# A change to a kernel

A Trainium2 kernel in Tile for eight cores. Each change is traced through the code before it is run; then its result is given, and at the end why.

## The kernel

This version passes the check below. Parts that the changes do not touch are left out, as marked.

~~~python
import numpy as np
import concourse.bass as bass
import concourse.tile as tile
from concourse import mybir
from concourse.kernels.custom_comms.mesh import tile_mesh_allgather_device
BF = mybir.dt.bfloat16
F32 = mybir.dt.float32
AF = mybir.ActivationFunctionType
OP = mybir.AluOpType
AX = mybir.AxisListType
GROUPS = [list(range(8))]
NT = 19
NC = 146
L = 16
WARM = 24
# ... lines 16 to 21 stand in the diff
def kernel(tc, ins, outs):
    nc = tc.nc
    out = outs[0]
    V, S, G, PE, SY = nc.vector, nc.scalar, nc.gpsimd, nc.tensor, nc.sync
    from contextlib import ExitStack
    es = ExitStack()
    cst = es.enter_context(tc.sbuf_pool(name="cst", bufs=1))
    gw = es.enter_context(tc.sbuf_pool(name="gw", bufs=2))
    prc_x = ExitStack()
    prc = prc_x.enter_context(tc.sbuf_pool(name="prc", bufs=1))
# ... lines 32 to 38 stand in the diff
    def T(shape, dt=BF, name=None):
        pool = late[0] if name in TML else prp if name in TMP else prc if name in TMC or name.startswith("x3_") else cst
        return pool.tile(shape, dt, name=name)
    import ml_dtypes
    ident_np = np.eye(128, dtype=np.float32)
    ident_d = nc.inline_tensor(ident_np.astype(ml_dtypes.bfloat16), name="k_ident")
    mask_np = np.zeros((2, 128, 2), dtype=np.float32)
    mask_np[1, :, 0] = 1.0
    mask_np[0, :, 1] = 1.0
    mask_d = nc.inline_tensor(mask_np, name="k_mask")
    ident = T([128, 128], name="ident")
    bas_b = T([128, 2, 3], name="bas_b")
    wsp = T([128, 2, 768], name="wsp")
    wba = T([128, 2, 256], name="wba")
    S.dma_start(out=bas_b[:], in_=ins["L0_tok_bases"].rearrange("(t p) k -> p t k", p=128))
    S.dma_start(out=ident[:], in_=ident_d[:, :])
    S.dma_start(out=wsp[:], in_=ins["L0_tok_W_spline"].rearrange("(t p) k -> p t k", p=128))
    S.dma_start(out=wba[:], in_=ins["L0_tok_W_base"].rearrange("(t p) k -> p t k", p=128))
    pid = SY.partition_id()
    half = pid % 2
    x = ins["x"][0].rearrange("c h w -> c (h w)").rearrange("(t p) n -> p t n", p=128)
    xr = T([128, 2, 2080], name="xr")
# ... lines 61 to 70 stand in the diff
    G.dma_start(out=gpre[:], in_=ins["L0_attn_g_pre"].rearrange("(t p) -> p t", p=128))
    htx = T([128, 2, 256], name="htx")
    txt = ins["txt"][0]
    SY.dma_start(out=htx[:], in_=txt[bass.ds(half * 256, 256), :].rearrange("(u p) e -> p u e", p=128))
    hx = T([64, 256], name="hx")
    SY.dma_start(out=hx[32:64, :], in_=txt[224:256, :])
    memk = T([128, 4], name="memk")
    SY.dma_start(out=memk[:], in_=ins["L0_attn_mem_kv"][0].rearrange("h d n -> (h d) n"))
    memv = T([128, 4], name="memv")
    SY.dma_start(out=memv[:], in_=ins["L0_attn_mem_kv"][1].rearrange("h d n -> (h d) n"))
    mask = T([128, 2], F32, name="mask")
    SY.dma_start(out=mask[:], in_=mask_d[bass.ds(half, 1), :, :].rearrange("o p k -> (o p) k"))
    wout = T([128, 256], name="wout")
    SY.dma_start(out=wout[:], in_=ins["L0_attn_w_out"][:, :])
    gout = T([128, 256], name="gout")
    SY.dma_start(out=gout[:], in_=ins["L0_attn_g_out"][:].partition_broadcast(128))
    bout = T([128, 256], name="bout")
    SY.dma_start(out=bout[:], in_=ins["L0_attn_b_out"][:].partition_broadcast(128))
    wih_n = T([128, 8, 256], name="wih_n")
    SY.dma_start(out=wih_n[:], in_=ins["L0_ffn_W_ih"].rearrange("(t p) k -> p t k", p=128))
    whh_n = T([128, 8, 256], name="whh_n")
    SY.dma_start(out=whh_n[:], in_=ins["L0_ffn_W_hh"].rearrange("(t p) k -> p t k", p=128))
    bihh = T([128, 2, 8], name="bihh")
    SY.dma_start(out=bihh[:, 0, :], in_=ins["L0_ffn_b_ih"].rearrange("(t p) -> p t", p=128))
    SY.dma_start(out=bihh[:, 1, :], in_=ins["L0_ffn_b_hh"].rearrange("(t p) -> p t", p=128))
    wl = T([128, 2, 2], name="wl")
    for l in range(2):
        SY.dma_start(out=wl[:, l, :], in_=ins["L0_ffn_W_lin"][l].rearrange("(t p) -> p t", p=128))
    bl = T([128, 2], name="bl")
    SY.dma_start(out=bl[:], in_=ins["L0_ffn_b_lin"][:].partition_broadcast(128))
# ... lines 101 to 116 stand in the diff
        return ps.tile(shape, dt, name=tag, tag=tag, bufs=bufs)
    def keep_warm(n):
# ... lines 119 to 127 stand in the diff
            k, ct = kk // 2, kk % 2
            for et in range(2):
                if k < 3:
                    src = wsp[:, et, ct * 384:(ct + 1) * 384].rearrange("p (c k) -> p k c", k=3)[:, k, :]
                else:
# ... lines 133 to 149 stand in the diff
    xnT = T([128, 2, NT * 128], name="xnT")
    kmx = T([128, 10], F32, name="kmx")
# ... lines 152 to 435 stand in the diff
            for u in range(2):
                for ct in range(2):
                    (S.copy if ct else V.tensor_copy)(out=x3T[:, :, ct, 132 + 8 * u:140 + 8 * u],
                                                      in_=pt[:, u, ct, :].rearrange("p (c s) -> p s c", s=16))
        else:
            for ct in range(2):
# ... lines 442 to 480 stand in the diff
        S.activation(X[g][:, 0].rearrange("p t c -> p (t c)"), gp[g][:, 0:2 * w], AF.Tanh)
        sgt = gw.tile([128, 3, 2, w], BF, name=f"sgt{g}")
        ng = 2 if k < XONLY - 1 else 3
        S.activation(sgt[:, 0:ng].rearrange("p j t c -> p (j t c)"), gp[g][:, 2 * w:(2 + 2 * ng) * w], AF.Sigmoid)
        return sgt
    def product(k, g, sgt):
        a, b = GCOL[g]
        tt_ = gw.tile([128, 2, 2, b - a], BF, name=f"tt{g}")
        V.tensor_tensor(tt_[:], sgt[:, 0:2], X[g][:], OP.mult)
        return tt_
    def state(k, g, tt_):
        a, b = GCOL[g]
        X[g] = new_x(g)
        V.tensor_tensor(X[g][:, 1], tt_[:, 0], tt_[:, 1], OP.add)
    def hidden(k, g, sgt):
        d, s = steps[k]
        a, b = GCOL[g]
        th = gw.tile([128, 2, b - a], BF, name=f"th{g}")
        S.activation(th[:], X[g][:, 1], AF.Tanh)
        if k >= WARM:
            hn = Hs[:, s, :, a:b]
        elif k == WARM - 1:
            hn = h0s[:, :, a:b]
        else:
            hn = gw.tile([128, 2, b - a], BF, name=f"h{g}")[:]
        V.tensor_tensor(hn, sgt[:, 2], th[:], OP.mult)
        if k == WARM - 1:
            if g == 0:
                V.tensor_scalar(h0s[:, :, 0:1], h0s[:, :, 0:1], mask[:, 0:1], None, OP.mult)
                V.tensor_scalar(X[g][:, 1, :, 0:1], X[g][:, 1, :, 0:1], mask[:, 0:1], None, OP.mult)
            G.tensor_copy(out=c0s[:, :, a:b], in_=X[g][:, 1])
        if k == WARM + 15:
            G.tensor_copy(out=c1s[:, :, a:b], in_=X[g][:, 1])
        hprev[g] = hn
    def cell(k, g):
        sgt = gates(k, g)
        tt_ = product(k, g, sgt)
        state(k, g, tt_)
        if k >= XONLY - 1:
            hidden(k, g, sgt)
    late_h = [None]
    def slot(k, g):
        xpart(k, g)
        hpart(k, g)
        sgt = gates(k, g)
        tt_ = product(k, g, sgt)
        if late_h[0] is not None:
            hidden(*late_h[0])
        state(k, g, tt_)
        late_h[0] = (k, g, sgt)
    def flush():
        hidden(*late_h[0])
        late_h[0] = None
    def account(s):
        dl = lp.tile([128, NC], F32, name="ct", bufs=2)
        for ct in range(2):
            PE.matmul(dl[:], wlr[:, ct, :], Hs[:, s, ct, :], start=ct == 0, stop=ct == 1)
        w = gw.tile([128, 2, NC], BF, name="w")
        V.scalar_tensor_tensor(w[:], dl[:].unsqueeze(1).to_broadcast([128, 2, NC]), thr[:, 0:1], Hs[:, s], OP.is_gt, OP.mult)
        G.tensor_tensor(Ss[:, s + 1], Ss[:, s], w[:], OP.add)
    def partial(t, a, extra=None):
        ob = lp.tile([128, 256], F32, name="co", bufs=3)
        for ct in range(2):
            dst = ob[:, ct * 128:(ct + 1) * 128]
            for i in range(3):
                PE.matmul(dst, a[ct][i], dg[:, i, ct, :], start=ct == 0 and i == 0, stop=False, skip_group_check=True)
            if extra is not None:
                PE.matmul(dst, extra[ct], ident[:], start=False, stop=False, skip_group_check=True)
        V.tensor_tensor(op[:, t, :], ob[:], h2[:, t, :], OP.add)
# ... lines 550 to 575 stand in the diff
    evo = evp.tile([128, 8, 18 * 256], BF, name="evo")
    Hs = T([128, 16, 2, NC], name="Hs")
    Ss = T([128, 17, 2, NC], name="Ss")
    G.memset(Ss[:, 0], 0.0)
    c1s = T([128, 2, NC], name="c1s")
    op = T([128, 18, 256], name="op")
    ev2 = T([128, 8, 260], F32, name="ev2")
    pay2 = T([128, 260], F32, name="pay2")
    cc_x = ExitStack()
    cc = cc_x.enter_context(tc.collective(replica_groups=GROUPS, shared_outs=[evo[:], ev2[:]], sems=6))
    incs = {}
    def send(q, dst, src):
        incs[q] = (cc.remote_dma_broadcast_einops(dst, src, remote_sem=cc.sems[q], repeat="R p f -> S p R f"), dst)
    def send_tiles(q, a, b):
        send(q, evo[:, :, a * 256:b * 256], op[:, a:b, :].rearrange("p t e -> p (t e)"))
    with tc.manual_schedule(engines=MAN):
        for k in range(WARM, K):
            s = steps[k][1]
            for g in range(NG):
                slot(k, g)
# ... lines 596 to 608 left out
    for ct in range(2):
# ... lines 610 to 612 left out
    V.tensor_copy(out=pay2[:, 256:258], in_=ce[:, :, 0, 128])
    V.tensor_copy(out=pay2[:, 258:260], in_=ce[:, :, 1, 16])
# ... lines 615 to 619 left out
    for ct in range(2):
        V.tensor_scalar(kx[:, ct], ce[:, ct, 1, 0:16].unsqueeze(2).to_broadcast([128, 16, 16]), fmb[:, ct:ct + 1], None, OP.mult)
        for i, src in enumerate((Hs[:, :, ct, 130:146], Ss[:, 0:16, ct, 130:146], Ss[:, 1:17, ct, 130:146])):
# ... lines 623 to 636 left out
    V.tensor_copy(out=car[:, :, 1, 0, :], in_=tt[:, :, 0, 0, :])
# ... lines 638 to 651 left out
        V.tensor_copy(out=kb[:, r, 1], in_=ksr[:, r, 1, :].unsqueeze(2).to_broadcast([128, 2, 128]))
# ... lines 653 to 655 left out
        S.copy(out=kT[:, r, :], in_=kp2[:])
# ... lines 657 to 663 left out
        S.dma_start(out=out[b, 4096 + hf * 256:4096 + (hf + 1) * 256, :].rearrange("(u p) e -> p u e", p=128), in_=tv)
    es.close()
~~~

## The check

Each version is built for the chip and then run in the instruction-level simulator with its race detector on. The run must end, and the outputs must be finite and agree with the reference within bounds. A version can fail by a data race, a semaphore race, a deadlock, NaN or inf, wrong values, a read of memory that it has not written, or a refusal by the build. The simulator fills memory that was never written with NaN and refuses most reads of bytes that still belong to an earlier tile. Tile gives a tile its slot at its first write; tiles of one tag take their slots in the order in which the code first writes them, while other ready work may be reordered; a deadlock over slots is found when the kernel is built.

## Change 1, to the kernel above

~~~diff
--- before.py
+++ after.py
@@ -16,6 +16,13 @@
 XONLY = 8
 GATE = (4, 5, 0, 1, 2, 3, 6, 7)
 GCOL = ((0, 49), (49, 98), (98, 146))
+QT0 = 45.0
+BT0 = 48.5
+CT0 = 67.5
+CTS = (0, 2.2, 3.6, 7.0, 10.6, 14.2, 17.8, 22.5, 27.5, 32.5)
+XTS = (10.3, 11.8, 13.8, 15.3, 17.4, 18.9, 21.0, 22.5)
+HT0 = 24.7
+SLOT = 0.87
 def input_shard_spec():
     b = ("core_a", "core_b")
     return {"x": (b, None, None, None), "txt": (b, None, None)}
@@ -32,7 +39,7 @@
     pre = ExitStack()
     prp = pre.enter_context(tc.sbuf_pool(name="prp", bufs=1))
     TMP = {"xr", "wsp", "wba", "wqkv_n", "htx", "hx", "wih_n", "whh_n", "wt", "sg", "sgb", "xnT", "vv", "ek", "sgh",
-           "wih_p", "gout", "gout16", "bd", "wr", "ma", "bout", "wout", "hb"}
+           "wih_p", "gout", "gout16", "bd", "tba", "tb2", "wr", "ma", "bout", "wout", "hb"}
     TMC = {"hy", "qT", "mcat", "n2", "mv2"}
     TML = {"Hs", "Ss", "op", "ev2", "pay2", "ce", "oneb", "kx", "htt", "car", "tot", "kb", "kT", "c1s"}
     late = []
@@ -61,10 +68,9 @@
     SY.dma_start(out=xr[:, 0, 32:2080], in_=x[:, 0, bass.ds(half * 2048, 2048)])
     SY.dma_start(out=xr[:, :, 0:32], in_=x[:, :, bass.ds((1 - half) * 2048 + 2016, 32)])
     SY.dma_start(out=xr[:, 1, 32:2080], in_=x[:, 1, bass.ds(half * 2048, 2048)])
-    tbias = T([128, 256], name="tbias")
-    G.memset(tbias[:], 0.0)
-    G.dma_start(out=tbias[0:1, :], in_=ins["L0_tok_b_spline"][None, :])
-    G.dma_start(out=tbias[1:2, :], in_=ins["L0_tok_b_base"][None, :])
+    tba = T([128, 2, 256], name="tba")
+    G.dma_start(out=tba[:, 0, :], in_=ins["L0_tok_b_spline"][:].partition_broadcast(128))
+    G.dma_start(out=tba[:, 1, :], in_=ins["L0_tok_b_base"][:].partition_broadcast(128))
     wqkv_n = T([128, 2, 384], name="wqkv_n")
     G.dma_start(out=wqkv_n[:], in_=ins["L0_attn_w_qkv"].rearrange("(t p) k -> p t k", p=128))
     gpre = T([128, 2], name="gpre")
@@ -101,16 +107,23 @@
     att = T([128, 2, 2], name="att")
     SY.dma_start(out=att[:, 0, :], in_=ins["L0_ffn_fw_att"][0].rearrange("(t p) -> p t", p=128))
     SY.dma_start(out=att[:, 1, :], in_=ins["L0_ffn_bw_att"][0].rearrange("(t p) -> p t", p=128))
-    bas = T([128, 2, 3], F32, name="bas")
-    V.tensor_copy(out=bas[:], in_=bas_b[:])
+    plan = []
+    def at(t, fn, *a):
+        plan.append((t, len(plan), fn, a))
     ones = T([128, 128], name="ones")
     V.memset(ones[:], 1.0)
     zero = T([128, 512], name="zero")
-    G.memset(zero[:], 0.0)
+    V.memset(zero[:], 0.0)
     onec = T([128, 1], name="onec")
     V.memset(onec[:], 1.0)
     nhalf = T([128, 8], F32, name="nhalf")
-    G.memset(nhalf[:], -0.5)
+    V.memset(nhalf[:], -0.5)
+    mv = T([128, NT + 1, 2], F32, name="mv")
+    bd = T([128, 3, 128], name="bd")
+    V.memset(bd[:], 0.0)
+    tb2 = T([128, 256], F32, name="tb2")
+    at(17.6, lambda: V.tensor_tensor(tb2[:], tba[:, 0, :], tba[:, 1, :], OP.add))
+    bas = T([128, 2, 3], F32, name="bas")
     psx = ExitStack()
     ps = psx.enter_context(tc.psum_pool(name="ps", bufs=1))
     def P(tag, shape, bufs, dt=F32):
@@ -119,9 +132,10 @@
         wz = P("cx", [128, 512], 1)
         for i in range(n):
             PE.matmul(wz[:], zero[:, 0:128], zero[:], start=True, stop=True, skip_group_check=True)
-    keep_warm(16)
+    at(10.0, keep_warm, 18)
+    at(13.0, lambda: V.tensor_copy(out=bas[:], in_=bas_b[:]))
     wt = T([128, 8, 256], name="wt")
-    for q in range(4):
+    def prep_wt(q):
         pt = P("pt", [128, 2, 256], 2, BF)
         for i in range(2):
             kk = q * 2 + i
@@ -133,17 +147,19 @@
                     src = wba[:, et, ct * 128:(ct + 1) * 128]
                 PE.transpose(pt[:, i, et * 128:(et + 1) * 128], src, ident[:])
         V.tensor_copy(out=wt[:, q * 2:(q + 1) * 2, :], in_=pt[:])
+    for q in range(4):
+        at(16.0 + 0.5 * q, prep_wt, q)
     wr = T([128, 2, 384], name="wr")
     gpre32 = T([128, 2], F32, name="gpre32")
-    V.tensor_copy(out=gpre32[:], in_=gpre[:])
-    for ct in range(2):
-        V.tensor_scalar(wr[:, ct, 0:128], wqkv_n[:, ct, 0:128], gpre32[:, ct:ct + 1], None, OP.mult)
-        V.tensor_scalar(wr[:, ct, 128:256], wqkv_n[:, ct, 256:384], gpre32[:, ct:ct + 1], None, OP.mult)
-        V.tensor_scalar(wr[:, ct, 256:384], wqkv_n[:, ct, 128:256], gpre32[:, ct:ct + 1], None, OP.mult)
+    def prep_wr():
+        V.tensor_copy(out=gpre32[:], in_=gpre[:])
+        for ct in range(2):
+            V.tensor_scalar(wr[:, ct, 0:128], wqkv_n[:, ct, 0:128], gpre32[:, ct:ct + 1], None, OP.mult)
+            V.tensor_scalar(wr[:, ct, 128:256], wqkv_n[:, ct, 256:384], gpre32[:, ct:ct + 1], None, OP.mult)
+            V.tensor_scalar(wr[:, ct, 256:384], wqkv_n[:, ct, 128:256], gpre32[:, ct:ct + 1], None, OP.mult)
+    at(19.0, prep_wr)
     sg = T([128, 8, 16, 130], name="sg")
     xv = xr[:].rearrange("p t (c s) -> p t s c", s=16)
-    mv = T([128, NT + 1, 2], F32, name="mv")
-    V.memset(mv[:], 1.0)
     hsc = T([128, 2, NT + 1], F32, name="hsc")
     hb = T([128, NT, 256], name="hb")
     hy = T([128, NT, 256], name="hy")
@@ -152,284 +168,389 @@
     qT = T([128, NT * 128], name="qT")
     vv = T([128, NT, 128], name="vv")
     wk = pre.enter_context(tc.sbuf_pool(name="wk", bufs=4))
+    hrc = {t: hb[:, t, :] for t in range(16)}
+    hrc.update({16: htx[:, 0, :], 17: htx[:, 1, :], 18: hx[:, :]})
     def rows(t):
         return 64 if t == 18 else 128
-    last_pow = [None]
-    def ln_pair(tiles, hsrc):
-        n = len(tiles)
-        t0 = tiles[0]
-        r = rows(t0)
-        for i, t in enumerate(tiles):
-            st = wk.tile([128, 6], F32, name="st", bufs=8)
-            V.bn_stats(out=st[:r, :], in_=hsrc[i])
-            V.bn_aggr(out=mv[:r, t, :], in_=st[:r, :])
+    def bases(a, b):
+        for ct in range(2):
+            sgb = wk.tile([128, 2, 130], BF, name="sgb")
+            S.activation(sgb[:], xv[:, ct, a:b, :], AF.Sigmoid)
+            G.tensor_tensor(sg[:, 6 + ct, a:b, :], sgb[:], xv[:, ct, a:b, :], OP.mult)
+            for k in range(3):
+                S.activation(sg[:, k * 2 + ct, a:b, :], xv[:, ct, a:b, :], AF.Sigmoid, scale=bas[:, ct, k:k + 1])
+    st = {}
+    def tok_tile(dst, lhs):
+        for kk in range(8):
+            PE.matmul(dst, lhs(kk), wt[:, kk, :], start=kk == 0, stop=kk == 7)
+    def tok(p):
+        hp = P("hp", [128, 2, 256], 2)
+        for i in range(2):
+            tok_tile(hp[:, i, :], lambda kk: sg[:, kk, 2 * p + i, 2:130])
+        st["hp", p] = hp
+    def tok_out(p):
+        V.tensor_tensor(hb[:, 2 * p:2 * p + 2, :], st.pop(("hp", p))[:], tb2[:].unsqueeze(1).to_broadcast([128, 2, 256]), OP.add)
+    sgh = T([128, 8, 32], name="sgh")
+    def halo_gather():
+        G.tensor_copy(out=sgh[:].rearrange("p k (j s) -> p k s j", j=2), in_=sg[:, :, :, 0:2])
+    def halo_tok():
+        hp = P("hp", [128, 2, 256], 2)
+        tok_tile(hp[0:32, 0, :], lambda kk: sgh[:, kk, :])
+        st["hp", "h"] = hp
+    def halo_out():
+        V.tensor_tensor(hx[0:32, :], st.pop(("hp", "h"))[0:32, 0, :], tb2[0:32, :], OP.add)
+    def ln_stats(tiles):
+        n, t0, r = len(tiles), tiles[0], rows(tiles[0])
+        for t in tiles:
+            s6 = wk.tile([128, 6], F32, name="st", bufs=8)
+            V.bn_stats(out=s6[:r, :], in_=hrc[t])
+            V.bn_aggr(out=mv[:r, t, :], in_=s6[:r, :])
         tmp = wk.tile([128, 2, 2], F32, name="tmp")
         V.tensor_scalar(tmp[:r, 0, 0:n], mv[:r, t0:t0 + n, 1], 1e-5, None, OP.add)
         V.tensor_scalar(tmp[:r, 1, 0:n], mv[:r, t0:t0 + n, 1], 1e-30, None, OP.max)
+        st["tmp", t0] = tmp
+    def ln_pow(tiles):
+        n, t0, r = len(tiles), tiles[0], rows(tiles[0])
         pw = wk.tile([128, 2, 2], F32, name="pw")
-        last_pow[0] = G.tensor_tensor(pw[:r, :, 0:n], tmp[:r, :, 0:n], nhalf[:r, 0:4].rearrange("p (a b) -> p a b", b=2)[:, :, 0:n], OP.pow)
+        G.tensor_tensor(pw[:r, :, 0:n], st.pop(("tmp", t0))[:r, :, 0:n],
+                        nhalf[:r, 0:4].rearrange("p (a b) -> p a b", b=2)[:, :, 0:n], OP.pow)
+        st["pw", t0] = pw
+    def ln_apply(tiles):
+        n, t0, r = len(tiles), tiles[0], rows(tiles[0])
+        pw = st.pop(("pw", t0))
         s2 = wk.tile([128, 2], F32, name="s2")
         V.scalar_tensor_tensor(s2[:r, 0:n], pw[:r, 0, 0:n], 1.6e13, pw[:r, 1, 0:n], OP.mult, OP.min)
+        xs = []
         V.tensor_scalar(hsc[:r, 0, t0:t0 + n], pw[:r, 0, 0:n], 1.0, None, OP.add)
         V.scalar_tensor_tensor(hsc[:r, 1, t0:t0 + n], mv[:r, t0:t0 + n, 0], -1.0, pw[:r, 0, 0:n], OP.mult, OP.mult)
-        pt = P("pt", [128, 2, 2, 128], 2, BF)
         for i, t in enumerate(tiles):
             xn = wk.tile([128, 256], BF, name="xn", bufs=4)
-            V.tensor_scalar(xn[:r, :], hsrc[i], mv[:r, t, 0:1], s2[:r, i:i + 1], OP.subtract, OP.mult)
+            V.tensor_scalar(xn[:r, :], hrc[t], mv[:r, t, 0:1], s2[:r, i:i + 1], OP.subtract, OP.mult)
+            xs.append(xn)
+        st["xn", t0] = xs
+    def ln_tr(tiles):
+        t0, r = tiles[0], rows(tiles[0])
+        pt = P("pt", [128, 2, 2, 128], 2, BF)
+        for i, xn in enumerate(st.pop(("xn", t0))):
             for ct in range(2):
                 PE.transpose(pt[:, ct, i, 0:r], xn[:r, ct * 128:(ct + 1) * 128], ident[:r, :r])
-        w = r * n
-        S.copy(out=xnT[:, :, t0 * 128:t0 * 128 + w], in_=pt[:].rearrange("p t i c -> p t (i c)")[:, :, 0:w])
-    def kmax_pair(g, t0):
+        st["pt", t0] = pt
+    def ln_out(tiles, on_act):
+        t0, r = tiles[0], rows(tiles[0])
+        w = r * len(tiles)
+        (S.copy if on_act else V.tensor_copy)(out=xnT[:, :, t0 * 128:t0 * 128 + w],
+                                              in_=st.pop(("pt", t0))[:].rearrange("p t i c -> p t (i c)")[:, :, 0:w])
+    def kmax_mm(p):
         kp = P("kp", [128, 256], 1)
         for ct in range(2):
-            PE.matmul(kp[:], wr[:, ct, 256:384], xnT[:, ct, t0 * 128:t0 * 128 + 256], start=ct == 0, stop=ct == 1)
-        V.tensor_reduce(out=kmx[:, g:g + 1], in_=kp[:], axis=AX.X, op=OP.max)
-    qn_ = [0]
-    def q_pair(tiles):
-        qn_[0] += 1
-        t0 = tiles[0]
-        n = len(tiles)
-        r = rows(t0)
-        qv = P(("qq", "qv")[qn_[0] % 2], [128, 2, 128], 1)
-        for i, t in enumerate(tiles):
+            PE.matmul(kp[:], wr[:, ct, 256:384], xnT[:, ct, p * 256:p * 256 + 256], start=ct == 0, stop=ct == 1)
+        st["kp", p] = kp
+    def kmax(p):
+        V.tensor_reduce(out=kmx[:, p:p + 1], in_=st.pop(("kp", p))[:], axis=AX.X, op=OP.max)
+    def hy_tile(t):
+        r = rows(t)
+        S.activation(hy[:r, t, :], hrc[t], AF.Identity, bias=hsc[:r, 1, t:t + 1], scale=hsc[:r, 0, t:t + 1])
+    def ln_at(t, tiles, on_act, p=None):
+        at(t, ln_stats, tiles)
+        at(t + 1.1, ln_pow, tiles)
+        at(t + 2.2, ln_apply, tiles)
+        at(t + 3.1, ln_tr, tiles)
+        at(t + 3.7, ln_out, tiles, on_act)
+        if p is not None:
+            at(t + 4.3, kmax_mm, p)
+            at(t + 4.8, kmax, p)
+    for p in range(8):
+        at(15.0 + 2.85 * p, bases, 2 * p, 2 * p + 2)
+        b0 = 19.4 + 2.9 * p
+        at(b0, tok, p)
+        at(b0 + 2.7, tok_out, p)
+        ln_at(b0 + 3.3, [2 * p, 2 * p + 1], p >= 6, p)
+    ln_at(17.0, [16, 17], False, 8)
+    at(42.0, halo_gather)
+    at(44.0, halo_tok)
+    at(44.8, halo_out)
+    ln_at(45.4, [18], True)
+    for i, t in enumerate((16, 17, 8, 9, 0, 1, 2, 3, 4, 5, 6, 7, 10, 11, 12, 13, 18, 14, 15)):
+        at(40.0 + 0.95 * i, hy_tile, t)
+    def q_mm(i, tiles):
+        r = rows(tiles[0])
+        qv = P(("qq", "qv")[i % 2], [128, 2, 256], 1)
+        for j, t in enumerate(tiles):
             for ct in range(2):
-                PE.matmul(qv[:r, i, :], xnT[:, ct, t * 128:t * 128 + r], wr[:, ct, 0:128], start=ct == 0, stop=ct == 1)
+                PE.matmul(qv[:r, j, 0:128], xnT[:, ct, t * 128:t * 128 + r], wr[:, ct, 0:128], start=ct == 0, stop=ct == 1)
+        st["q", i] = qv
+    def q_max(i, tiles):
+        n, r = len(tiles), rows(tiles[0])
         qm = wk.tile([128, 8], F32, name="qm")
-        qsrc = qv[:r, 0:n, :].rearrange("p i (h d) -> p i h d", d=32)
+        qsrc = st["q", i][:r, 0:n, 0:128].rearrange("p i (h d) -> p i h d", d=32)
         V.tensor_reduce(out=qm[:r, 0:4 * n].rearrange("p (i h) -> p i h", h=4), in_=qsrc, axis=AX.X, op=OP.max)
         qs = wk.tile([128, 2, 4, 32], BF, name="qs")
         V.tensor_tensor(qs[:r, 0:n], qsrc,
                         qm[:r, 0:4 * n].rearrange("p (i h) -> p i h", h=4).unsqueeze(3).to_broadcast([r, n, 4, 32]), OP.subtract)
+        st["q", i] = qs
+    def q_exp(i, tiles):
+        n, r = len(tiles), rows(tiles[0])
         eq = wk.tile([128, 2, 4, 32], BF, name="eq")
-        S.activation(eq[:r, 0:n], qs[:r, 0:n], AF.Exp)
+        S.activation(eq[:r, 0:n], st["q", i][:r, 0:n], AF.Exp)
+        st["q", i] = eq
+    def q_sum(i, tiles):
+        n, r = len(tiles), rows(tiles[0])
         qsum = wk.tile([128, 8], F32, name="qsum")
-        V.tensor_reduce(out=qsum[:r, 0:4 * n], in_=eq[:r, 0:n].rearrange("p i h d -> p (i h) d"), axis=AX.X, op=OP.add)
+        V.tensor_reduce(out=qsum[:r, 0:4 * n], in_=st["q", i][:r, 0:n].rearrange("p i h d -> p (i h) d"), axis=AX.X, op=OP.add)
         qrec = wk.tile([128, 8], F32, name="qrec")
         V.reciprocal(qrec[:r, 0:4 * n], qsum[:r, 0:4 * n])
+        st["qr", i] = qrec
+    def q_norm(i, tiles):
+        n, r = len(tiles), rows(tiles[0])
         qn = wk.tile([128, 2, 128], BF, name="qn")
-        G.tensor_tensor(qn[:r, 0:n].rearrange("p i (h d) -> p (i h) d", d=32), eq[:r, 0:n].rearrange("p i h d -> p (i h) d"),
-                        qrec[:r, 0:4 * n].unsqueeze(2).to_broadcast([r, 4 * n, 32]), OP.mult)
-        qtp = P(("kp", "cx")[qn_[0] % 2], [128, 256], 1, BF)
-        for i, t in enumerate(tiles):
-            PE.transpose(qtp[:, i * 128:i * 128 + r], qn[:r, i, :], ident[:r, :r])
-        w = r * n
-        S.copy(out=qT[:, t0 * 128:t0 * 128 + w], in_=qtp[:, 0:w])
-    def hy_pair(tiles, hsrc):
+        G.tensor_tensor(qn[:r, 0:n].rearrange("p i (h d) -> p (i h) d", d=32), st["q", i][:r, 0:n].rearrange("p i h d -> p (i h) d"),
+                        st.pop(("qr", i))[:r, 0:4 * n].unsqueeze(2).to_broadcast([r, 4 * n, 32]), OP.mult)
+        st["q", i] = qn
+    def q_tr(i, tiles):
+        r = rows(tiles[0])
+        qtp = P("pt", [128, 256], 2, BF)
+        for j, t in enumerate(tiles):
+            PE.transpose(qtp[:, j * 128:j * 128 + r], st["q", i][:r, j, :], ident[:r, :r])
+        st["q", i] = qtp
+    def q_out(i, tiles):
         t0 = tiles[0]
-        n = len(tiles)
-        r = rows(t0)
-        for i, t in enumerate(tiles):
-            S.activation(hy[:r, t, :], hsrc[i], AF.Identity, bias=hsc[:r, 1, t:t + 1], scale=hsc[:r, 0, t:t + 1])
-    def tok_tile(dst, lhs):
-        r = dst.shape[0]
-        for kk in range(8):
-            PE.matmul(dst, lhs(kk), wt[:, kk, :], start=kk == 0, stop=False)
-        PE.matmul(dst, ones[:, 0:r], tbias[:], start=False, stop=True)
-    def bases(a, b):
-        for ct in range(2):
-            sgb = wk.tile([128, 4, 130], BF, name="sgb")
-            S.activation(sgb[:, 0:b - a], xv[:, ct, a:b, :], AF.Sigmoid)
-            G.tensor_tensor(sg[:, 6 + ct, a:b, :], sgb[:, 0:b - a], xv[:, ct, a:b, :], OP.mult)
-            for k in range(3):
-                S.activation(sg[:, k * 2 + ct, a:b, :], xv[:, ct, a:b, :], AF.Sigmoid, scale=bas[:, ct, k:k + 1])
-    hrc = {t: hb[:, t, :] for t in range(16)}
-    hrc.update({16: htx[:, 0, :], 17: htx[:, 1, :], 18: hx[:, :]})
-    for a, b in ((0, 2), (2, 4), (4, 8), (8, 12), (12, 16)):
-        bases(a, b)
-    for g in range(4):
-        if g == 1:
-            ln_pair([16, 17], [hrc[16], hrc[17]])
-            kmax_pair(8, 16)
-        for pr in (2 * g, 2 * g + 1):
-            t0 = 2 * pr
-            hp = P(("hp", "hp", "qv")[pr % 3], [128, 2, 256], (2, 2, 1)[pr % 3])
-            for i in range(2):
-                tok_tile(hp[:, i, :], lambda kk: sg[:, kk, t0 + i, 2:130])
-            (V.tensor_copy if g < 2 else S.copy)(out=hb[:, t0:t0 + 2, :], in_=hp[:])
-            ln_pair([t0, t0 + 1], [hb[:, t0, :], hb[:, t0 + 1, :]])
-            kmax_pair(pr, t0)
-            if g >= 2:
-                hy_pair([t0, t0 + 1], [hrc[t0], hrc[t0 + 1]])
-    wz = P("cx", [128, 512], 1)
-    for i in range(16):
-        PE.matmul(wz[:, 0:256], zero[:, 0:128], xnT[:, 1, 12 * 128:14 * 128], start=True, stop=True, skip_group_check=True)
+        w = rows(t0) * len(tiles)
+        S.copy(out=qT[:, t0 * 128:t0 * 128 + w], in_=st.pop(("q", i))[:, 0:w])
+    for i, tiles in enumerate([[16, 17], [8, 9], [10, 11], [0, 1], [2, 3], [4, 5], [6, 7], [12, 13], [18], [14, 15]]):
+        b0 = QT0 + 1.3 * i
+        for dt_, fn in ((0, q_mm), (0.5, q_max), (1.3, q_exp), (1.75, q_sum), (2.35, q_norm), (3.1, q_tr), (3.5, q_out)):
+            at(b0 + dt_, fn, i, tiles)
     m3 = T([128, 3], F32, name="m3")
     s3 = T([128, 3], F32, name="s3")
     nm3 = T([128, 2], F32, name="nm3")
-    V.tensor_reduce(out=m3[:, 2:3], in_=memk[:], axis=AX.X, op=OP.max)
-    V.tensor_scalar(nm3[:, 0:1], m3[:, 2:3], -1.0, None, OP.mult)
     ekm = T([128, 4], name="ekm")
-    S.activation(ekm[:], memk[:], AF.Exp, bias=nm3[:, 0:1])
-    V.tensor_reduce(out=s3[:, 2:3], in_=ekm[:], axis=AX.X, op=OP.add)
-    mt = P("pt", [4, 2, 128], 2, BF)
-    PE.transpose(mt[:, 0, :], ekm[:], ident[:])
-    PE.transpose(mt[:, 1, :], memv[:], ident[:])
     mts = T([4, 2, 128], name="mts")
-    V.tensor_copy(out=mts[:], in_=mt[:])
-    cm = P("kp", [128, 128], 1)
-    PE.matmul(cm[:], mts[:, 1, :], mts[:, 0, :], start=True, stop=True)
-    bd = T([128, 3, 128], name="bd")
-    V.memset(bd[:], 0.0)
-    for h in range(4):
-        sl = slice(32 * h, 32 * h + 32)
-        V.tensor_copy(out=bd[sl, 2, sl], in_=cm[sl, sl])
     gout16 = T([128, 256], F32, name="gout16")
-    V.tensor_scalar(gout16[:], gout[:], 16.0, None, OP.mult)
+    def mem_a():
+        V.tensor_reduce(out=m3[:, 2:3], in_=memk[:], axis=AX.X, op=OP.max)
+        V.tensor_scalar(nm3[:, 0:1], m3[:, 2:3], -1.0, None, OP.mult)
+        V.tensor_scalar(gout16[:], gout[:], 16.0, None, OP.mult)
+    def mem_b():
+        S.activation(ekm[:], memk[:], AF.Exp, bias=nm3[:, 0:1])
+    def mem_c():
+        V.tensor_reduce(out=s3[:, 2:3], in_=ekm[:], axis=AX.X, op=OP.add)
+        mt = P("pt", [4, 2, 128], 2, BF)
+        PE.transpose(mt[:, 0, :], ekm[:], ident[:])
+        PE.transpose(mt[:, 1, :], memv[:], ident[:])
+        st["mt"] = mt
+    def mem_d():
+        V.tensor_copy(out=mts[:], in_=st.pop("mt")[:])
+    def mem_e():
+        cm = P("kp", [128, 128], 1)
+        PE.matmul(cm[:], mts[:, 1, :], mts[:, 0, :], start=True, stop=True)
+        st["cm"] = cm
+    def mem_f():
+        cm = st.pop("cm")
+        for h in range(4):
+            sl = slice(32 * h, 32 * h + 32)
+            V.tensor_copy(out=bd[sl, 2, sl], in_=cm[sl, sl])
+    for t, fn in ((57.0, mem_a), (57.4, mem_b), (58.0, mem_c), (58.7, mem_d), (59.4, mem_e), (60.0, mem_f)):
+        at(t, fn)
     pay = T([128, 34], F32, name="pay")
     mneg = T([128, 1], name="mneg")
-    V.tensor_reduce(out=mneg[:], in_=kmx[:, 0:9], axis=AX.X, op=OP.max, negate=True)
-    V.tensor_scalar(pay[:, 32:33], mneg[:], -1.0, None, OP.mult)
     mdg = T([128, 128], name="mdg")
     mneg32 = T([128, 1], F32, name="mneg32")
-    V.tensor_copy(out=mneg32[:], in_=mneg[:])
-    V.tensor_scalar(mdg[:], ident[:], mneg32[:], None, OP.mult)
     ek = T([128, 18, 128], name="ek")
-    cx = P("cx", [128, 130], 1)
-    for pr in range(9):
-        t0 = 2 * pr
-        kv = P(("hp", "hp", "qv")[pr % 3], [128, 2, 256], (2, 2, 1)[pr % 3])
+    ev1 = T([128, 8, 34], F32, name="ev1")
+    def warm_b():
+        wz = P("cx", [128, 512], 1)
+        for i in range(10):
+            PE.matmul(wz[:, 0:256], zero[:, 0:128], xnT[:, 1, 12 * 128:14 * 128], start=True, stop=True, skip_group_check=True)
+    def k_max():
+        V.tensor_reduce(out=mneg[:], in_=kmx[:, 0:9], axis=AX.X, op=OP.max, negate=True)
+        V.tensor_copy(out=mneg32[:], in_=mneg[:])
+        V.tensor_scalar(mdg[:], ident[:], mneg32[:], None, OP.mult)
+        V.tensor_scalar(pay[:, 32:33], mneg[:], -1.0, None, OP.mult)
+        st["cx"] = P("cx", [128, 130], 1)
+    def kv_mm(p):
+        kv = P("hp", [128, 2, 256], 2)
         for i in range(2):
-            t = t0 + i
+            t = 2 * p + i
             for ct in range(2):
                 PE.matmul(kv[:, i, :], xnT[:, ct, t * 128:(t + 1) * 128], wr[:, ct, 128:384],
                           start=i == 0 and ct == 0, stop=False, skip_group_check=True)
             PE.matmul(kv[:, i, 128:256], ones[:], mdg[:], start=False, stop=i == 1, skip_group_check=True)
-        S.activation(ek[:, t0:t0 + 2, :], kv[:, :, 128:256], AF.Exp)
-        S.copy(out=vv[:, t0:t0 + 2, :], in_=kv[:, :, 0:128])
-        for t in (t0, t0 + 1):
+        st["kv", p] = kv
+    def kv_act(p):
+        kv = st.pop(("kv", p))
+        S.activation(ek[:, 2 * p:2 * p + 2, :], kv[:, :, 128:256], AF.Exp)
+        V.tensor_copy(out=vv[:, 2 * p:2 * p + 2, :], in_=kv[:, :, 0:128])
+    def ctx_mm(p):
+        cx = st["cx"]
+        for t in (2 * p, 2 * p + 1):
             PE.matmul(cx[:, 0:128], vv[:, t, :], ek[:, t, :], start=t == 0, stop=t == 17, skip_group_check=True)
             PE.matmul(cx[:, 128:129], ek[:, t, :], onec[:], start=False, stop=t == 17, skip_group_check=True)
-    for h in range(4):
-        sl = slice(32 * h, 32 * h + 32)
-        V.tensor_copy(out=pay[sl, 0:32], in_=cx[sl, sl])
-    V.tensor_copy(out=pay[:, 33:34], in_=cx[:, 128:129])
-    ev1 = T([128, 8, 34], F32, name="ev1")
-    tile_mesh_allgather_device(tc, ev1[:], pay[:], "R p f -> S p R f", replica_groups=GROUPS)
+    def ctx_out():
+        cx = st.pop("cx")
+        for h in range(4):
+            sl = slice(32 * h, 32 * h + 32)
+            V.tensor_copy(out=pay[sl, 0:32], in_=cx[sl, sl])
+        V.tensor_copy(out=pay[:, 33:34], in_=cx[:, 128:129])
+        tile_mesh_allgather_device(tc, ev1[:], pay[:], "R p f -> S p R f", replica_groups=GROUPS)
+    at(BT0 - 4.0, warm_b)
+    at(BT0, k_max)
+    for p in range(9):
+        b0 = BT0 + 0.6 + 0.88 * p
+        at(b0, kv_mm, p)
+        at(b0 + 1.0, kv_act, p)
+        at(b0 + 2.0, ctx_mm, p)
+    at(BT0 + 0.6 + 0.88 * 8 + 2.6, ctx_out)
     bsum = T([128, 8], F32, name="bsum")
-    V.tensor_tensor(bsum[:], bihh[:, 0, :], bihh[:, 1, :], OP.add)
     wih_p = T([128, 8, 256], name="wih_p")
     w0c = T([128, 8], F32, name="w0c")
-    V.tensor_copy(out=w0c[:], in_=wih_n[:, :, 0])
-    for j in range(0, 8, 2):
-      with tc.issue_after(last_pow[0].ins):
-        G.tensor_tensor(wih_p[:, j:j + 2, :], wih_n[:, j:j + 2, :], w0c[:, j:j + 2].unsqueeze(2).to_broadcast([128, 2, 256]), OP.subtract)
-    V.tensor_copy(out=wih_p[:, :, 0], in_=bsum[:])
     wihT = T([128, 2, 1024], name="wihT")
     whhT = T([128, 2, 1024], name="whhT")
-    for dst, src in ((wihT, wih_p), (whhT, whh_n)):
-        for ct in range(2):
-            for j in range(0, 8, 4):
-                pt = P("pt", [128, 512], 2, BF)
-                for i in range(4):
-                    PE.transpose(pt[:, i * 128:(i + 1) * 128], src[:, j + i, ct * 128:(ct + 1) * 128], ident[:])
-                V.tensor_copy(out=dst[:, ct, j * 128:(j + 4) * 128], in_=pt[:])
     wlr = T([128, 2, 128], name="wlr")
-    for ct in range(2):
-      with tc.issue_after(last_pow[0].ins):
-        G.tensor_tensor(wlr[:, ct, :], wl[:, 1, ct:ct + 1].to_broadcast([128, 128]), wl[:, 0, ct:ct + 1].to_broadcast([128, 128]), OP.subtract)
     thr = T([128, 1], F32, name="thr")
-    V.tensor_tensor(thr[:], bl[:, 0:1], bl[:, 1:2], OP.subtract)
     att32 = T([128, 2, 2], F32, name="att32")
-    V.tensor_copy(out=att32[:], in_=att[:])
     fmb = T([128, 2], F32, name="fmb")
-    V.tensor_tensor(fmb[:], att32[:, 0, :], att32[:, 1, :], OP.subtract)
     dg = T([128, 3, 2, 128], name="dg")
     nbw = T([128, 2], F32, name="nbw")
-    V.tensor_scalar(nbw[:], att32[:, 1, :], -1.0, None, OP.mult)
-    for ct in range(2):
+    def lw_small():
+        V.tensor_tensor(bsum[:], bihh[:, 0, :], bihh[:, 1, :], OP.add)
+        V.tensor_copy(out=w0c[:], in_=wih_n[:, :, 0])
+        V.tensor_tensor(thr[:], bl[:, 0:1], bl[:, 1:2], OP.subtract)
+        V.tensor_copy(out=att32[:], in_=att[:])
+        V.tensor_tensor(fmb[:], att32[:, 0, :], att32[:, 1, :], OP.subtract)
+        V.tensor_scalar(nbw[:], att32[:, 1, :], -1.0, None, OP.mult)
+    def lw_sub(j):
+        G.tensor_tensor(wih_p[:, j:j + 2, :], wih_n[:, j:j + 2, :], w0c[:, j:j + 2].unsqueeze(2).to_broadcast([128, 2, 256]), OP.subtract)
+    def lw_bias():
+        V.tensor_copy(out=wih_p[:, :, 0], in_=bsum[:])
+    def lw_tr(i):
+        src, dst = ((wih_p, wihT), (whh_n, whhT))[i // 4]
+        ct, j = (i // 2) % 2, 4 * (i % 2)
+        pt = P("pt", [128, 512], 2, BF)
+        for n in range(4):
+            PE.transpose(pt[:, n * 128:(n + 1) * 128], src[:, j + n, ct * 128:(ct + 1) * 128], ident[:])
+        V.tensor_copy(out=dst[:, ct, j * 128:(j + 4) * 128], in_=pt[:])
+    def lw_dg(ct):
         V.tensor_scalar(dg[:, 0, ct, :], ident[:], 2.0, None, OP.mult)
         V.tensor_scalar(dg[:, 1, ct, :], ident[:], att32[:, 0, ct:ct + 1], None, OP.mult)
         V.tensor_scalar(dg[:, 2, ct, :], ident[:], nbw[:, ct:ct + 1], None, OP.mult)
-    CORD = [[16, 17], [18], [8, 9], [10, 11], [12, 13], [14, 15], [0, 1], [2, 3], [4, 5], [6, 7]]
-    hp = P("hp", [128, 2, 256], 2)
-    sgh = T([128, 8, 32], name="sgh")
-    G.tensor_copy(out=sgh[:].rearrange("p k (j s) -> p k s j", j=2), in_=sg[:, :, :, 0:2])
-    tok_tile(hp[0:32, 0, :], lambda kk: sgh[:, kk, :])
-    V.tensor_copy(out=hx[0:32, :], in_=hp[0:32, 0, :])
-    ln_pair([18], [hx[:, :]])
-    for tiles in CORD:
-        q_pair(tiles)
-    for tiles in ([16, 17], [18], [0, 1], [2, 3], [4, 5], [6, 7]):
-        hy_pair(tiles, [hrc[t] for t in tiles])
-    pidv = V.partition_id()
-    pr2 = T([128, 2, 34], F32, name="pr2")
-    V.tensor_copy(out=pr2[:], in_=ev1[:, bass.ds((pidv // 2) * 2, 2), :])
-    V.tensor_copy(out=m3[:, 0:2], in_=pr2[:, :, 32])
-    V.tensor_copy(out=s3[:, 0:2], in_=pr2[:, :, 33])
-    V.tensor_reduce(out=nm3[:, 1:2], in_=m3[:], axis=AX.X, op=OP.max, negate=True)
-    a3 = T([128, 3], F32, name="a3")
-    S.activation(a3[:], m3[:], AF.Exp, bias=nm3[:, 1:2])
-    t3 = T([128, 3], F32, name="t3")
-    V.tensor_tensor(t3[:], a3[:], s3[:], OP.mult)
-    ssum = T([128, 2], F32, name="ssum")
-    V.tensor_reduce(out=ssum[:, 0:1], in_=t3[:], axis=AX.X, op=OP.add)
-    V.reciprocal(ssum[:, 1:2], ssum[:, 0:1])
-    coef = T([128, 3], F32, name="coef")
-    V.tensor_scalar(coef[:], a3[:], ssum[:, 1:2], 32.0 ** -0.5, OP.mult, OP.mult)
-    for h in range(4):
-        sl = slice(32 * h, 32 * h + 32)
-        V.tensor_copy(out=bd[sl, 0:2, sl], in_=pr2[sl, :, 0:32])
-    mp = [P(tg, [128, 256], n) for tg, n in (("hp", 2), ("qv", 1), ("hp", 2))]
-    for i in range(3):
-        PE.matmul(mp[i][:], bd[:, i, :], wout[:], start=True, stop=True)
-    ma = T([128, 256], F32, name="ma")
-    V.tensor_scalar(ma[:], mp[2][:], coef[:, 2:3], None, OP.mult)
-    V.scalar_tensor_tensor(ma[:], bout[:], 0.25, ma[:], OP.mult, OP.add)
-    V.scalar_tensor_tensor(ma[:], mp[0][:], coef[:, 0:1], ma[:], OP.mult, OP.add)
+    def lw_lin(ct):
+        G.tensor_tensor(wlr[:, ct, :], wl[:, 1, ct:ct + 1].to_broadcast([128, 128]), wl[:, 0, ct:ct + 1].to_broadcast([128, 128]), OP.subtract)
+    at(44.0, lw_small)
+    for i in range(4):
+        at(46.6 + 1.3 * i, lw_sub, 2 * i)
+    at(54.0, lw_bias)
+    for ct in range(2):
+        at(52.5 + 1.3 * ct, lw_lin, ct)
+        at(62.2 + ct, lw_dg, ct)
+    for i in range(8):
+        at(58.6 + 0.55 * i, lw_tr, i)
+    def merge_kv():
+        pidv = V.partition_id()
+        pr2 = T([128, 2, 34], F32, name="pr2")
+        V.tensor_copy(out=pr2[:], in_=ev1[:, bass.ds((pidv // 2) * 2, 2), :])
+        V.tensor_copy(out=m3[:, 0:2], in_=pr2[:, :, 32])
+        V.tensor_copy(out=s3[:, 0:2], in_=pr2[:, :, 33])
+        V.tensor_reduce(out=nm3[:, 1:2], in_=m3[:], axis=AX.X, op=OP.max, negate=True)
+        a3 = T([128, 3], F32, name="a3")
+        S.activation(a3[:], m3[:], AF.Exp, bias=nm3[:, 1:2])
+        t3 = T([128, 3], F32, name="t3")
+        V.tensor_tensor(t3[:], a3[:], s3[:], OP.mult)
+        ssum = T([128, 2], F32, name="ssum")
+        V.tensor_reduce(out=ssum[:, 0:1], in_=t3[:], axis=AX.X, op=OP.add)
+        V.reciprocal(ssum[:, 1:2], ssum[:, 0:1])
+        coef = T([128, 3], F32, name="coef")
+        V.tensor_scalar(coef[:], a3[:], ssum[:, 1:2], 32.0 ** -0.5, OP.mult, OP.mult)
+        for h in range(4):
+            sl = slice(32 * h, 32 * h + 32)
+            V.tensor_copy(out=bd[sl, 0:2, sl], in_=pr2[sl, :, 0:32])
+        mp = [P(tg, [128, 256], n) for tg, n in (("hp", 2), ("qv", 1), ("hp", 2))]
+        for i in range(3):
+            PE.matmul(mp[i][:], bd[:, i, :], wout[:], start=True, stop=True)
+        ma = T([128, 256], F32, name="ma")
+        V.tensor_scalar(ma[:], mp[2][:], coef[:, 2:3], None, OP.mult)
+        V.scalar_tensor_tensor(ma[:], bout[:], 0.25, ma[:], OP.mult, OP.add)
+        V.scalar_tensor_tensor(ma[:], mp[0][:], coef[:, 0:1], ma[:], OP.mult, OP.add)
+        V.scalar_tensor_tensor(mcat[:, 0:256], mp[1][:], coef[:, 1:2], ma[:], OP.mult, OP.add)
+        V.tensor_tensor(mcat[:, 256:512], mcat[:, 0:256], gout16[:], OP.mult)
     mcat = T([128, 512], name="mcat")
-    V.scalar_tensor_tensor(mcat[:, 0:256], mp[1][:], coef[:, 1:2], ma[:], OP.mult, OP.add)
-    V.tensor_tensor(mcat[:, 256:512], mcat[:, 0:256], gout16[:], OP.mult)
+    at(CT0 - 2.0, merge_kv)
     h2 = T([128, NT, 256], name="h2")
     x3T = T([128, 16, 2, 148], name="x3T")
     n2 = T([128, 20], F32, name="n2")
     x3s = [T([128, 256], name=f"x3_{i}") for i in range(6)]
     for i in range(6):
         V.memset(x3s[i][:, 0:1], 1.0)
-    xi = [0]
     mv2 = T([128, NT + 1, 2], F32, name="mv2")
-    psx.close()
-    pre.close()
-    wc = prc_x.enter_context(tc.sbuf_pool(name="wc", bufs=4))
+    NG = len(GCOL)
     lpx = ExitStack()
-    lp = lpx.enter_context(tc.psum_pool(name="lp", bufs=1))
-    gp = [lp.tile([128, 512], F32, name=f"gp{g}") for g in range(len(GCOL))]
-    def c_pair(tiles):
-        n = len(tiles)
-        t0 = tiles[0]
-        r = rows(t0)
-        ops = []
+    gp = []
+    pools = {}
+    def switch():
+        psx.close()
+        pre.close()
+        pools["wc"] = prc_x.enter_context(tc.sbuf_pool(name="wc", bufs=4))
+        pools["lp"] = lpx.enter_context(tc.psum_pool(name="lp", bufs=1))
+        gp.extend(pools["lp"].tile([128, 512], F32, name=f"gp{g}") for g in range(NG))
+    CORD = [[16, 17], [18], [8, 9], [10, 11], [12, 13], [14, 15], [0, 1], [2, 3], [4, 5], [6, 7]]
+    seq = [t for tiles in CORD for t in tiles]
+    def c_mm(tiles):
+        r = rows(tiles[0])
         for t in tiles:
-            if xi[0] + len(ops) < 3:
-                op_ = gp[xi[0] + len(ops)]
-            else:
-                op_ = lp.tile([128, 512], F32, name="co", bufs=3)
+            n = seq.index(t)
+            op_ = gp[n] if n < NG else pools["lp"].tile([128, 512], F32, name="co", bufs=3)
             PE.matmul(op_[:r, :], qT[:, t * 128:t * 128 + r], mcat[:], start=True, stop=True)
-            jk = wc.tile([128, 256], BF, name="jk")
-            S.activation(jk[:r, :], op_[:r, 0:256], AF.Square, accum_out=n2[:r, t:t + 1])
-            ops.append(op_)
-        so = wc.tile([128, 2, 2], F32, name="so")
+            st["co", t] = op_
+    def c_sq(tiles):
+        r = rows(tiles[0])
+        for t in tiles:
+            jk = pools["wc"].tile([128, 256], BF, name="jk")
+            S.activation(jk[:r, :], st["co", t][:r, 0:256], AF.Square, accum_out=n2[:r, t:t + 1])
+    def c_max(tiles):
+        n, t0, r = len(tiles), tiles[0], rows(tiles[0])
+        so = pools["wc"].tile([128, 2, 2], F32, name="so")
         V.tensor_scalar(so[:r, 0, 0:n], n2[:r, t0:t0 + n], 1e-24, None, OP.max)
+        st["so", t0] = so
+    def c_pow(tiles):
+        n, t0, r = len(tiles), tiles[0], rows(tiles[0])
+        so = st["so", t0]
         G.tensor_tensor(so[:r, 1, 0:n], so[:r, 0, 0:n], nhalf[:r, 0:n], OP.pow)
+    def c_h2(tiles):
+        n, t0, r = len(tiles), tiles[0], rows(tiles[0])
+        so = st.pop(("so", t0))
         for i, t in enumerate(tiles):
-            V.scalar_tensor_tensor(h2[:r, t, :], ops[i][:r, 256:512], so[:r, 1, i:i + 1], hy[:r, t, :], OP.mult, OP.add)
-            st = wc.tile([128, 6], F32, name="st", bufs=8)
-            V.bn_stats(out=st[:r, :], in_=h2[:r, t, :])
-            V.bn_aggr(out=mv2[:r, t, :], in_=st[:r, :])
-        rs = wc.tile([128, 2, 2], F32, name="rs")
+            V.scalar_tensor_tensor(h2[:r, t, :], st.pop(("co", t))[:r, 256:512], so[:r, 1, i:i + 1], hy[:r, t, :], OP.mult, OP.add)
+        for i, t in enumerate(tiles):
+            s6 = pools["wc"].tile([128, 6], F32, name="st", bufs=8)
+            V.bn_stats(out=s6[:r, :], in_=h2[:r, t, :])
+            V.bn_aggr(out=mv2[:r, t, :], in_=s6[:r, :])
+        rs = pools["wc"].tile([128, 2, 2], F32, name="rs")
         V.tensor_scalar(rs[:r, 0, 0:n], mv2[:r, t0:t0 + n, 1], 1e-5, None, OP.add)
+        st["rs", t0] = rs
+    def c_pow2(tiles):
+        n, t0, r = len(tiles), tiles[0], rows(tiles[0])
+        rs = st["rs", t0]
         G.tensor_tensor(rs[:r, 1, 0:n], rs[:r, 0, 0:n], nhalf[:r, 0:n], OP.pow)
-        pt = lp.tile([128, 2, 2, 128], BF, name="ct", bufs=2)
-        for i, t in enumerate(tiles):
-            x3 = x3s[xi[0] % 6]
-            xi[0] += 1
+    def c_x3(tiles):
+        t0, r = tiles[0], rows(tiles[0])
+        rs = st.pop(("rs", t0))
+        for i, t in reversed(list(enumerate(tiles))):
+            x3 = x3s[seq.index(t) % 6]
             if i:
                 V.scalar_tensor_tensor(rs[:r, 0, i:i + 1], mv2[:r, t, 0:1], -1.0, rs[:r, 1, i:i + 1], OP.mult, OP.mult)
                 S.activation(x3[:r, 1:256], h2[:r, t, 1:256], AF.Identity, bias=rs[:r, 0, i:i + 1], scale=rs[:r, 1, i:i + 1])
             else:
                 V.tensor_scalar(x3[:r, 1:256], h2[:r, t, 1:256], mv2[:r, t, 0:1], rs[:r, 1, i:i + 1], OP.subtract, OP.mult)
+    def c_tr(tiles):
+        t0, r = tiles[0], rows(tiles[0])
+        pt = pools["lp"].tile([128, 2, 2, 128], BF, name="ct", bufs=2)
+        for i, t in enumerate(tiles):
+            x3 = x3s[seq.index(t) % 6]
             for ct in range(2):
                 PE.transpose(pt[:, i, ct, 0:r], x3[:r, ct * 128:(ct + 1) * 128], ident[:r, :r])
+        st["ct", t0] = pt
+    def c_out(tiles):
+        t0 = tiles[0]
+        pt = st.pop(("ct", t0))
         if t0 < 16:
             S.copy(out=x3T[:, t0:t0 + 2, :, 2:130], in_=pt[:])
         elif t0 == 16:
@@ -442,39 +563,40 @@
                 im = pt[:, 0, ct, 0:32].rearrange("p (j s) -> p s j", j=2)
                 tx = pt[:, 0, ct, 32:64].rearrange("p (j s) -> p s j", j=2)
                 V.tensor_copy(out=x3T[:, :, ct, 0:2], in_=im)
-                hsel = wc.tile([128, 16, 2], F32, name="hsel")
+                hsel = pools["wc"].tile([128, 16, 2], F32, name="hsel")
                 V.tensor_scalar(hsel[:], im, mask[:, 1:2], None, OP.mult)
                 V.scalar_tensor_tensor(x3T[:, :, ct, 130:132], tx, mask[:, 0:1], hsel[:], OP.mult, OP.add)
+    at(CT0 - 0.01, switch)
+    for t, tiles in zip(CTS, CORD):
+        for dt_, fn in ((0, c_mm), (0.3, c_sq), (1.2, c_max), (1.4, c_pow), (2.2, c_h2), (3.9, c_pow2), (4.7, c_x3), (5.4, c_tr), (5.9, c_out)):
+            at(CT0 + t + dt_, fn, tiles)
     h0s = T([128, 2, NC], name="h0s")
     c0s = T([128, 2, NC], name="c0s")
-    NG = len(GCOL)
     steps = [(2, s) for s in range(8, 16)] + [(1, s) for s in range(16)] + [(0, s) for s in range(16)]
     steps = steps[len(steps) - WARM - 16:]
     hprev = [None] * NG
     X = [None] * NG
-    last_pe = [None]
+    def new_x(g):
+        a, b = GCOL[g]
+        return gw.tile([128, 2, 2, b - a], BF, name=f"X{g}", bufs=3)
+    for g in range(NG):
+        X[g] = new_x(g)
+        V.memset(X[g][:, 1], 0.0)
     def xpart(k, g):
         d, s = steps[k]
         a, b = GCOL[g]
         w = b - a
-        with tc.issue_after(last_pe[0]) if last_pe[0] is not None else ExitStack():
-            for n, j in enumerate(GATE[:6] if k < XONLY - 1 else GATE):
-                for ct in range(2):
-                    ins_ = PE.matmul(gp[g][:, n * w:(n + 1) * w], wihT[:, ct, j * 128:(j + 1) * 128], x3T[:, s, ct, 2 - d + a:2 - d + b],
-                                     start=(n == 0 and ct == 0), stop=(k < XONLY and ct == 1), skip_group_check=True)
-        last_pe[0] = ins_.ins
+        for n, j in enumerate(GATE[:6] if k < XONLY - 1 else GATE):
+            for ct in range(2):
+                PE.matmul(gp[g][:, n * w:(n + 1) * w], wihT[:, ct, j * 128:(j + 1) * 128], x3T[:, s, ct, 2 - d + a:2 - d + b],
+                          start=(n == 0 and ct == 0), stop=(k < XONLY and ct == 1), skip_group_check=True)
     def hpart(k, g):
         a, b = GCOL[g]
         w = b - a
-        with tc.issue_after(last_pe[0]):
-            for n, j in enumerate(GATE):
-                for ct in range(2):
-                    ins_ = PE.matmul(gp[g][:, n * w:(n + 1) * w], whhT[:, ct, j * 128:(j + 1) * 128], hprev[g][:, ct, :],
-                                     start=False, stop=ct == 1, skip_group_check=True)
-        last_pe[0] = ins_.ins
-    def new_x(g):
-        a, b = GCOL[g]
-        return gw.tile([128, 2, 2, b - a], BF, name=f"X{g}", bufs=3)
+        for n, j in enumerate(GATE):
+            for ct in range(2):
+                PE.matmul(gp[g][:, n * w:(n + 1) * w], whhT[:, ct, j * 128:(j + 1) * 128], hprev[g][:, ct, :],
+                          start=False, stop=ct == 1, skip_group_check=True)
     def gates(k, g):
         a, b = GCOL[g]
         w = b - a
@@ -550,26 +672,26 @@
     def img_partial(t):
         partial(t, [[Hs[:, t, ct, 0:128], Ss[:, t, ct, 0:128], Ss[:, t + 1, ct, 0:128]] for ct in range(2)])
     K = len(steps)
-    order = CORD[2:]
-    for tiles in CORD[:3]:
-        c_pair(tiles)
-    for g in range(NG):
-        X[g] = new_x(g)
-        V.memset(X[g][:, 1], 0.0)
+    sv = {}
+    for k in range(WARM):
+        for g in range(NG):
+            if k < XONLY:
+                b0 = CT0 + XTS[k] + 0.45 * g
+            else:
+                b0 = CT0 + HT0 + SLOT * (3 * (k - XONLY) + g)
+            at(b0 - 0.4, xpart, k, g)
+            if k >= XONLY:
+                at(b0, hpart, k, g)
+            at(b0 + 0.66, lambda k, g: sv.__setitem__((k, g), gates(k, g)), k, g)
+            at(b0 + 1.2, lambda k, g: sv.__setitem__((k, g, 1), product(k, g, sv[k, g])), k, g)
+            at(b0 + 1.5, lambda k, g: state(k, g, sv.pop((k, g, 1))), k, g)
+            if k >= XONLY - 1:
+                at(b0 + 1.76, lambda k, g: hidden(k, g, sv.pop((k, g))), k, g)
     MAN = {mybir.EngineType.PE, mybir.EngineType.Activation, mybir.EngineType.DVE}
-    for k in range(14):
-        if k % 2 == 0 and k // 2 + 1 < len(order):
-            c_pair(order[k // 2 + 1])
-        for g in range(NG):
-            xpart(k, g)
-            if k >= XONLY:
-                hpart(k, g)
-            cell(k, g)
-    with tc.manual_schedule(engines=MAN):
-        for k in range(14, WARM):
-            for g in range(NG):
-                slot(k, g)
-        flush()
+    with tc.manual_schedule(engines=MAN | {mybir.EngineType.Pool}):
+        for t, n, fn, a in sorted(plan, key=lambda e: e[:2]):
+            fn(*a)
+    lp = pools["lp"]
     prc_x.close()
     evp = es.enter_context(tc.sbuf_pool(name="evp", bufs=1))
     late.append(evp)
~~~

### Trace

1. Hunks in order.
 - Constants: `QT0`, `BT0`, `CT0`, `CTS`, `XTS`, `HT0`, `SLOT` become plan times.
 - `TMP` gains `tba` and `tb2`. `tbias` (two rows plus a ones-matmul) becomes `tba`, broadcast to 128 partitions.
 - Memsets of `zero` and `nhalf` move to VectorE. `mv` loses its memset; `bd` is cleared early.
 - The prologue's compute, memsets apart, becomes functions filed by `at(t, ...)` and emitted in time order under `manual_schedule(engines=MAN | Pool)`. PSUM tags stay `cx`, `pt`, `hp`, `kp`, `qq`, `qv`. `qtp` moves to `pt`, `kv` uses only `hp`, `qv` is widened to [128,2,256].
 - `c_pair` is split into nine functions. `switch` closes `ps`/`prp` and opens `wc`/`lp`. Steps k<24 become planned items, and `issue_after` goes.

2. Does any reader get emitted before its writer? Tile derives dependencies from code order, so the times decide this.
 - `bas` is written at 13.0; `bases(0)` runs at 15.0. `prep_wt` runs at 16.0 to 17.5 and `tok(0)` at 19.4. `tb2` is written at 17.6 and read by `tok_out(0)` at 22.1. `prep_wr` is at 19.0; its first reader is `kmax_mm(8)` at 17+4.3=21.3.
 - Middle trip p=4: `bases` 26.4, `tok` 31.0, `tok_out` 33.7, stats 34.3, `ln_out` 38.0; `q_mm(1)` on [8,9] is at 46.3.
 - Last trip p=7: `bases` 34.95, `tok` 39.7, `ln_out` 46.7, `kmax` 47.8, before `k_max` at 48.5. `q_mm(9)` is at 56.7.
 - `warm_b` at 44.5 reads tiles 12 and 13; their `ln_out` is at 43.8.

3. Halo and hy: `halo_gather` at 42.0 follows the last `bases`. `halo_out` at 44.8 precedes `ln_stats([18])` at 45.4. `hy_tile(18)` at 55.2 and `hy_tile(14)` at 56.15 follow their `ln_apply` at 47.6 and 45.2. With the `mv` memset gone, tile 18 reads only `mv[:r, ...]` with r=64, which `bn_aggr` wrote.

4. Does the new bias add give the same value? `V.tensor_tensor(hb..., hp, tb2...to_broadcast, OP.add)` has one PSUM input and one SBUF input, within the limit of one PSUM tensor that the Trainium skill's PSUM page sets. Both bias rows are summed in `tb2`. Values agree up to rounding.

5. PSUM pool size: `cx` 1, `pt` 2, `kp` 1, `hp` 2, `qq` 1, `qv` 1 make 8 banks, each tile at most 2 KiB. `lp` has three `gp`, three `co` and two `ct`, also 8. SBUF: the four `sgb` slots shrink from 1040 to 520 bytes, paying for `tba` and `tb2`.

6. Slots under fixed order. `hp`: `tok(p)` lives 2.7 and the next starts 2.9 later. `kv_mm(2)` at 50.86 takes the slot freed by `kv_act(0)` at 50.1; `kv_mm(8)` at 56.14 follows `kv_act(6)` at 55.38. `kp`: `kmax_mm` to `kmax` is 0.5; `cm` runs 59.4 to 60.0. `cx`: `warm_b` 44.5, then one tile first written at 51.1 and last read at 58.74. `qq`/`qv`: each `q_mm` is read 0.5 later, and the tag recurs after 2.6.

7. `pt` has two slots. Are three ever alive? `mem_c` writes `mt` at 58.0, with `mem_d` at 58.7. `q_tr(8)` writes at 58.5, with `q_out(8)` at 58.9. `lw_tr(0)` allocates at 58.6, so it is a third tile.
 - Its VectorE copy stands before `mem_d`'s copy in the same queue, so the `mt` slot cannot free first: that route is a cycle.
 - The other slot is freed by `S.copy` in `q_out(8)`. That needs only `q_tr(8)`, which is ahead of `lw_tr(0)` on TensorE, and `q_norm(8)` at 57.75 on Pool.
 - ScalarE work just ahead is `q_exp(9)` at 58.0, fed by `q_max(9)` at 57.2. Nothing there waits on `lw_tr(0)`. So ScalarE frees a slot and the third tile takes it, if the allocator hands out whichever slot is free; a strict rotation would deadlock. Tile allocates "from free pool", which favours the first.
 - `lw_tr(1)` at 59.15 and later find at most one other tile alive.

8. Does anything use `ps` or `prp` after `switch` at 67.49? The latest users are `lw_tr(7)` 62.45 and `merge_kv` 65.5. `c_mm` starts at 67.5 with `pools["lp"]` set. All are in order.

9. kv and context: `kv_act` reads one bank from ScalarE and VectorE. Tile serialises two engines on one bank of a tensor, so no collision. In `ctx_mm`, only t=0 has `start`, the column 128 matmul finds its bit clear, and t=17 is last.

10. Merge and weights: `lw_small` 44.0, `lw_sub` up to 50.5, `lw_bias` 54.0, `lw_tr` from 58.6. `mem_f` fills `bd[:,2]` at 60.0, and `merge_kv` fills the rest before its matmuls. The allgather is emitted at 58.74 after `pay` is complete, the same point on every core; its inside is not shown.

11. The c stages: `co` takes two tiles at `c_mm` and frees them at +2.2, while the next pair starts at least 3.4 later (from [8,9] on). `ct` lives 0.5. In `c_x3` the reversed order writes `rs[:,0,1:2]` before its ScalarE use. Index `seq.index(t) % 6` gives 0,1 / 2 / 3,4 / 5,0, the same in `c_tr`.

12. Is `x3T` ready for each step? Relative to `CT0`: k=0 needs s=8, `c_out` 9.5, `xpart` 9.9. k=2: 12.9 against 13.4. k=6: 20.1 against 20.6. k=8: 23.7 against 24.3. k=10: 28.4 against 29.52. k=14: 38.4 against 39.96. Side columns come from [16,17] at 5.9 and [18] at 8.1.

13. Recurrence: the smallest gap is 1.5. `xpart(k)` at +1.1 follows the earlier gates at +0.66, and gates at +2.16 follow `state` at +1.5. `hidden(7,0)` at 24.26 precedes `hpart(8,0)` at 24.7. Later slots repeat at 2.61, past `hidden` at 1.76. `X` has three slots and `sgt` two, enough for that. `hidden(23,g)` leaves `h0s` in `hprev` for `slot(24,g)`.

14. Weighing: every reader follows its writer, and values match the earlier arithmetic. The riskiest new access is the third `pt` tile in `lw_tr(0)`, closed by `S.copy(out=qT...)` in `q_out(8)` on another engine. The remaining doubts are that slot and the allgather inside the manual block; a failure would most likely be a slot deadlock at build. The forecast is a pass.

Verdict before the run: it passes the check (chance of passing: 68 in 100).

### Result

The version passed the check.

## Why change 1 passed

A near version read memory that it had not written, or went out of bounds:

~~~text
concourse.bass_interp.WorkerFailure: Worker process crashed during simulation: 1 (exit code 1), 2 (exit code 1), 3 (exit code 1), 4 (exit code 1), 5 (exit code 1), 6 (exit code 1), 7 (exit code 1), 8 (exit code 1)
Worker 1 raised RuntimeError: Attempt to read data for sbuf tensor x3T_214 (id: 73) accessed memory that's partially uninitialized
(The other workers' errors are in this exception's `raised`, and on stderr.)
~~~

From that version to this one:

~~~diff
--- before.py
+++ after.py
@@ -21,6 +21,6 @@
 CT0 = 67.5
 CTS = (0, 2.2, 3.6, 7.0, 10.6, 14.2, 17.8, 22.5, 27.5, 32.5)
-XTS = (9.8, 11.3, 13.3, 14.8, 16.9, 18.4, 20.5, 22.0)
-HT0 = 24.2
+XTS = (10.3, 11.8, 13.8, 15.3, 17.4, 18.9, 21.0, 22.5)
+HT0 = 24.7
 SLOT = 0.87
 def input_shard_spec():
~~~

The near version broke in the order of `x3T`'s writes against `xpart`'s reads, because `sorted(plan, ...)` turns times into code order and Tile builds dependencies from that order. A read filed before its writer therefore does not wait for that writer. This rule comes from the code and the build model.

Step k=0 is `(2, 8)` and reads `x3T[:, 8, ct, 0:49]` for g=0. `c_out([8, 9])` fills columns 2 to 129 by `S.copy(out=x3T[:, t0:t0 + 2, :, 2:130], ...)`, filed at `CT0` + 3.6 + 5.9, so 9.5 after `CT0`.

Here `XTS[0]` is 10.3 and `at(b0 - 0.4, xpart, k, g)` files the read at 9.9, behind the write. In the near version 9.8 gave 9.4, ahead of it. Columns 0 and 1 were already written by the [18] group, which fits "partially uninitialized" on `x3T_214`. The message names only the tensor, but `xpart(0, 0)` is the first read of `x3T` in the plan and stood ahead of the write it needs; g=1 stood at 9.85, after the write.

At k=2, 4 and 6 the near version's times tied nominally with `c_out` (12.9, 16.5, 20.1). The new values leave 0.5 there. The near k=8 read, 23.8, already followed its write at 23.7; now it is 24.3.

On a chip. No chip run of this version is shown, and a pass in the simulator leaves that open.

The trace in hindsight. The forecast was right. Step 12 decided it: it compared `c_out` at 9.5 with `xpart` at 9.9 for k=0, the margin that the near version lacked, and its other pairs recount (12.9/13.4, 20.1/20.6, 23.7/24.3, 28.4/29.52, 38.4/39.96). 

Step 14 ranked the third `pt` tile as the riskiest access, while the neighbouring run broke at step 12's place. Step 7 left open whether the allocator takes any free slot; the build passed, so no deadlock arises from `lw_tr(0)`. Step 10 left the allgather's inside unseen; the pass settles that for the checker only.

To carry over. When code order comes from sorted plan times, compare for each consumer its earliest filed time, offsets included, with its producer's time. Here a lead subtracted in `b0 - 0.4` decided whether the first read of `x3T` stood after its write.
